# Separate x + hW buffers in the ring for the layer-norm phase, deeper prefetch of variances, reordered start-up, and an on-chip broadcast of the first block's r row

A Trainium2 kernel in raw Bass, reviewed for correctness before it was run.

## The reference

~~~python
import numpy as np
import jax
import jax.numpy as jnp
def _softmax(x, axis=-1):
    return jax.nn.softmax(x, axis=axis)
def _gelu(x):
    return jax.nn.gelu(x, approximate=True)
def _silu(x):
    return jax.nn.silu(x)
def _sigmoid(x):
    return jax.nn.sigmoid(x)
def _layernorm(x, axis=-1, eps=1e-5):
    m = jnp.mean(x, axis=axis, keepdims=True)
    v = jnp.var(x, axis=axis, keepdims=True)
    return (x - m) / jnp.sqrt(v + eps)
def _scatter_add(tgt, idx, src, axis=0):
    return tgt.at[idx].add(src)
def _segment_sum(src, seg, n):
    return jax.ops.segment_sum(src, seg, n)
kernel_name = 'mk_adj_preln_d1_adj_256_60d84c'
def setup_inputs(seed: int = 0):
    np.random.seed(seed)
    _w = jnp.asarray
    def _rec_inputs():
        import jax
        import jax.numpy as jnp
        _gk = jax.random.key(seed)
        x = -0.0005207 + 1.001 * jax.random.normal(jax.random.fold_in(_gk, 1), (8192, 256), jnp.float32)
        _a = jax.random.bernoulli(jax.random.fold_in(_gk, 2), 0.00390625, (8192, 8192))
        adj = _a.astype(jnp.int32)
        return x, adj
    x, adj = _rec_inputs()
    def _L0_gnn_setup():
        import jax, jax.numpy as jnp
        import numpy as np
        NEG_INF = -9000000000000000.0
        key = jax.random.key(seed)
        k1, k2, k3, k4 = jax.random.split(key, 4)
        N, F = (8192, 256)
        node = jax.random.normal(k1, (N, F), dtype=jnp.float32)
        adj = jax.random.randint(k2, (N, N), 0, 2, dtype=jnp.int32)
        W = jax.random.normal(k3, (F, F), dtype=jnp.float32) * (1.0 / np.sqrt(F))
        a = jax.random.normal(k4, (2 * F, 1), dtype=jnp.float32) * (1.0 / np.sqrt(F))
        return {'node': node, 'adj': adj, 'W': W, 'a': a}
    _L0_gnn_all = _L0_gnn_setup()
    _L0_gnn_in = {k: v for k, v in _L0_gnn_all.items() if k in ('W', 'a', )}
    del _L0_gnn_all
    return {
        "x": x,
        "adj": adj,
        "L0_gnn_W": _L0_gnn_in["W"],
        "L0_gnn_a": _L0_gnn_in["a"],
    }
def reference(x, adj, L0_gnn_W, L0_gnn_a):
    import jax
    import jax.numpy as jnp
    def _L0_gnn_ref(node, adj, W, a):
        import jax, jax.numpy as jnp
        import numpy as np
        NEG_INF = -9000000000000000.0
        h = node @ W
        Fdim = W.shape[0]
        s1 = h @ a[:Fdim, 0]
        s2 = h @ a[Fdim:, 0]
        e = jax.nn.leaky_relu(s1[:, None] + s2[None, :], negative_slope=0.01)
        e = jnp.where(adj > 0, e, jnp.float32(NEG_INF))
        att = jax.nn.softmax(e, axis=1)
        return h + att @ node
    h = jnp.maximum(_layernorm(x, axis=-1), 0.0)
    x = x + _L0_gnn_ref(h, adj, L0_gnn_W, L0_gnn_a)
    return x
_drawn_inputs = setup_inputs
def setup_inputs(seed=0):
    import zlib
    import numpy as np
    out = dict(_drawn_inputs(seed))
    spreads = {}
    factors = {}
    for name, (base, spread) in spreads.items():
        noise = np.random.default_rng([zlib.crc32(name.encode()), seed]).standard_normal(out[name].shape)
        drawn = base * np.exp(spread * noise) if base else spread * noise
        out[name] = jnp.asarray(drawn.astype(out[name].dtype))
    for name, factor in factors.items():
        out[name] = (out[name] * factor).astype(out[name].dtype)
    return out
~~~

## The kernel before

This version passed the check below.

~~~python
from contextlib import ExitStack
import concourse.bass as bass
from concourse import mybir
P = 128
EPS = 1e-5
SLOPE = 0.01
TINY = 1e-30
ALU = mybir.AluOpType
ACT = mybir.ActivationFunctionType
AX_X = mybir.AxisListType.X
F32 = mybir.dt.float32
F32R = mybir.dt.float32r
I32 = mybir.dt.int32
def gat_layer(nc: bass.Bass, x: bass.AP, adj_t: bass.AP, w: bass.AP, a: bass.AP, out: bass.AP):
    N, F = x.shape
    T = N // P
    NB, _, _, IB = adj_t.shape
    TB = IB // P
    FD = F + 2
    KF = F // P
    G = 4
    XS = 4
    NG = T // G
    NI = NG // XS
    PG = G // 2
    U = 8
    Q = T // U
    HS = 4
    LS = 2
    assert TB == 8 and G * F == IB and PG == 2 and NI >= 3 and Q >= 3
    x_t = x.rearrange("(t p) f -> p t f", p=P)
    out_t = out.rearrange("(t p) f -> p t f", p=P)
    adj_flat = adj_t.rearrange("b t p i -> p (b t) i")
    r_dram = nc.dram_tensor("r_rows", [T, P], F32, kind="Internal").ap()
    with ExitStack() as ctx:
        def sb(name, shape, dt):
            return ctx.enter_context(nc.sbuf_tensor(name, shape, dt))
        def sem(name):
            return ctx.enter_context(nc.semaphore(name))
        node_hi = sb("node_hi", [P, T, FD], F32R)
        node_lo = sb("node_lo", [P, T, F], F32R)
        ring = sb("ring", [P, U, IB], I32)
        w_buf = sb("w_buf", [P, LS, IB], F32)
        p_hi = sb("p_hi", [P, HS, IB], F32R)
        p_lo = sb("p_lo", [P, LS, IB], F32R)
        r_buf = sb("r_buf", [P, 2, IB], F32)
        wx = sb("wx", [P, KF, FD], F32)
        acc = sb("acc", [P, TB, FD], F32)
        f1 = sb("f1", [P, T], F32)
        f2 = sb("f2", [P, T], F32)
        neg_f1 = sb("neg_f1", [P, T], F32)
        s_cols = sb("s_cols", [P, T, 2], F32)
        tmp = sb("tmp", [P, 2, T], F32)
        ident = sb("ident", [P, P], F32)
        s2_max = sb("s2_max", [P, 2], F32)
        stats = sb("stats", [P, G, 6], F32)
        rstd = sb("rstd", [P, 2, G], F32)
        shift = sb("shift", [P, 2, G], F32)
        nrm = sb("nrm", [P, 8, G], F32)
        denom = sb("denom", [P, 2, TB], F32)
        psum = ctx.enter_context(nc.psum_tensor("psum", [P, 8, 512], F32))
        ring_f = ring[:, :, :].bitcast(F32)
        ones = node_hi[:, :, F:FD]
        xg = [ring_f[:, s, :].rearrange("p (k f) -> p k f", f=F) for s in range(XS)]
        node = [w_buf[:, 0, :].rearrange("p (k f) -> p k f", f=F), w_buf[:, 1, :].rearrange("p (k f) -> p k f", f=F),
                acc[:, 0:G, 0:F], acc[:, G:2 * G, 0:F]]
        node_t = [r_buf[:, 0, 0:2 * F], r_buf[:, 0, 2 * F:4 * F]]
        a_row = r_buf[:, 1, 0:2 * F].rearrange("p (s f) -> p s f", s=2)
        products = r_buf[:, 0, :].rearrange("p (n f) -> p n f", f=F)
        r_turned = r_buf[0:T, 1, 0:P]
        r_cols = tmp[:, 1, :]
        mean_diff, mean_sum, squares, square_diff, var_eps, std, rs0, newton = (nrm[:, n, :] for n in range(8))
        s1, s2 = s_cols[:, :, 0], s_cols[:, :, 1]
        x_loaded = [sem(f"x_loaded{s}") for s in range(XS)]
        xh_stored = [sem(f"xh_stored{s}") for s in range(XS)]
        weights_loaded = sem("weights_loaded")
        ident_ready = sem("ident_ready")
        ones_ready = sem("ones_ready")
        wx_ready = sem("wx_ready")
        stats_done = sem("stats_done")
        moments_done = sem("moments_done")
        var_ready = sem("var_ready")
        std_ready = sem("std_ready")
        newton_done = sem("newton_done")
        norm_ready = sem("norm_ready")
        node_ready = sem("node_ready")
        hi_ready = sem("hi_ready")
        lo_ready = sem("lo_ready")
        turned = sem("turned")
        node_t_ready = sem("node_t_ready")
        h_ready = sem("h_ready")
        h_used = sem("h_used")
        s2_max_ready = sem("s2_max_ready")
        c_ready = sem("c_ready")
        arguments_ready = sem("arguments_ready")
        exps_ready = sem("exps_ready")
        factors_ready = sem("factors_ready")
        r_ready = sem("r_ready")
        row_loaded = [sem(f"row_loaded{slot}") for slot in range(2)]
        adj_loaded = [sem(f"adj_loaded{u}") for u in range(U // 2)]
        w_ready = sem("w_ready")
        t_ready = sem("t_ready")
        p_hi_ready = sem("p_hi_ready")
        p_lo_ready = sem("p_lo_ready")
        step_done = sem("step_done")
        acc_ready = sem("acc_ready")
        acc_free = sem("acc_free")
        denom_done = sem("denom_done")
        scaled = sem("scaled")
        acc_stored = sem("acc_stored")
        block = ctx.enter_context(nc.Block())
        @block.sync
        def _(sp):
            sp.dma_start(wx[:, :, 0:F], w.rearrange("(k p) n -> p k n", p=P)).then_inc(weights_loaded, 16)
            sp.dma_start(a_row, a.rearrange("(s n) o -> (s n o)", s=2).partition_broadcast(P)
                         .rearrange("p (s n) -> p s n", s=2)).then_inc(weights_loaded, 16)
            for s in range(XS):
                sp.dma_start(xg[s], x_t[:, s * G:(s + 1) * G, :]).then_inc(x_loaded[s], 16)
            for u in range(XS // 2, U // 2):
                sp.dma_start(ring[:, 2 * u:2 * u + 2, :], adj_flat[:, 2 * u:2 * u + 2, :]).then_inc(adj_loaded[u], 16)
            def store_xh(g, s):
                sp.wait_ge(h_used, 2 + (g + 1) * PG)
                sp.dma_start(out_t[:, bass.ts(g, G), :], xg[s]).then_inc(xh_stored[s], 16)
            with sp.Fori(0, NI - 1) as i:
                for s in range(XS):
                    store_xh(i * XS + s, s)
                    sp.wait_ge(xh_stored[s], 16 * (i + 1))
                    sp.dma_start(xg[s], x_t[:, bass.ts((i + 1) * XS + s, G), :]).then_inc(x_loaded[s], 16)
            for s in range(XS):
                store_xh((NI - 1) * XS + s, s)
            for u in range(XS // 2):
                for s in (2 * u, 2 * u + 1):
                    sp.wait_ge(xh_stored[s], 16 * NI)
                sp.dma_start(ring[:, 2 * u:2 * u + 2, :], adj_flat[:, 2 * u:2 * u + 2, :]).then_inc(adj_loaded[u], 16)
            with sp.Fori(1, NB * Q) as n:
                for u in range(U // 2):
                    sp.wait_ge(p_lo_ready, n * U + (2 * u + 2 - U))
                    sp.dma_start(ring[:, 2 * u:2 * u + 2, :],
                                 adj_flat[:, bass.ts(n * (U // 2) + u, 2), :]).then_inc(adj_loaded[u], 16)
        @block.gpsimd
        def _(pool):
            nc.gpsimd.memset(ident[:, :], 0.0).then_inc(ident_ready, 1)
            pool.wait_ge(ident_ready, 1)
            nc.gpsimd.affine_select(out=ident[:, :], in_=ident[:, :], compare_op=ALU.not_equal, fill=1.0, base=0,
                                    pattern=[[-1, P]], channel_multiplier=1).then_inc(ident_ready, 1)
            nc.gpsimd.memset(ones.bitcast(F32), 1.0).then_inc(ones_ready, 1)
            def low_node(g, s):
                pool.wait_ge(hi_ready, g + 1)
                pool.wait_ge(ones_ready, 1)
                nc.gpsimd.tensor_tensor(node_lo[:, bass.ts(g, G), :], node[s],
                                        node_hi[:, bass.ts(g, G), 0:F].bitcast(F32), ALU.subtract).then_inc(lo_ready, 1)
            with pool.Fori(0, NI) as i:
                for s in range(XS):
                    low_node(i * XS + s, s)
            pool.wait_ge(s2_max_ready, 1)
            nc.gpsimd.partition_all_reduce(s2_max[:, 1:2], s2_max[:, 0:1], P, bass.bass_isa.ReduceOp.max)\
                .then_inc(c_ready, 1)
            def load_row(b, slot):
                pool.dma_start(r_buf[:, slot, :], r_dram.rearrange("t p -> (t p)")[bass.ts(b, IB)].partition_broadcast(P))\
                    .then_inc(row_loaded[slot], 16)
            def add_out(b):
                pool.wait_ge(scaled, b + 1)
                pool.dma_start(out_t[:, bass.ts(b, TB), :], acc[:, :, 0:F], accum_op=ALU.add).then_inc(acc_stored, 16)
            pool.wait_ge(acc_free, TB)
            pool.dma_start(r_dram, r_turned).then_inc(acc_stored, 16)
            pool.wait_ge(acc_stored, 16)
            load_row(0, 0)
            load_row(1, 1)
            for s in range(XS):
                pool.wait_ge(xh_stored[s], 16 * NI)
            with pool.Fori(0, NB // 2 - 1) as i:
                for slot in range(2):
                    pool.wait_ge(w_ready, (2 * i + slot + 1) * T)
                    load_row(2 * i + slot + 2, slot)
                    add_out(2 * i + slot)
            add_out(NB - 2)
            add_out(NB - 1)
            pool.wait_ge(acc_stored, 16 * (NB + 1))
        @block.scalar
        def _(act):
            def root(g):
                act.wait_ge(var_ready, g + 1)
                nc.scalar.activation(std, var_eps, ACT.Sqrt).then_inc(std_ready, 1)
            def nodes(g, s):
                act.wait_ge(norm_ready, g + 1)
                for k in range(G):
                    nc.scalar.activation(node[s][:, k, :], xg[s][:, k, :], ACT.Relu, bias=shift[:, s % 2, k:k + 1],
                                         scale=rstd[:, s % 2, k:k + 1]).then_inc(node_ready, 1)
            def high_node(g, s):
                act.wait_ge(node_ready, (g + 1) * G)
                nc.scalar.activation(node_hi[:, bass.ts(g, G), 0:F], node[s], ACT.Copy).then_inc(hi_ready, 1)
            def copy_turned(g, pair):
                act.wait_ge(turned, g * PG + pair + 1)
                nc.scalar.activation(node_t[pair], psum[:, pair, :], ACT.Copy).then_inc(node_t_ready, 1)
            def group(g, s, ahead):
                copy_turned(g, 0)
                if ahead >= 1:
                    act.wait_ge(lo_ready, g)
                    nodes(g + 1, (s + 1) % XS)
                if ahead >= 2:
                    root(g + 2)
                copy_turned(g, 1)
                if ahead >= 1:
                    high_node(g + 1, (s + 1) % XS)
            act.wait_ge(wx_ready, KF * 2)
            root(0)
            nodes(0, 0)
            high_node(0, 0)
            root(1)
            act.wait_ge(lo_ready, 1)
            with act.Fori(0, NI - 1) as i:
                for s in range(XS):
                    group(i * XS + s, s, 2)
            for s in range(XS):
                group((NI - 1) * XS + s, s, XS - 1 - s)
            act.wait_ge(arguments_ready, 2)
            nc.scalar.activation(f1[:, :], tmp[:, 0, :], ACT.Exp).then_inc(exps_ready, 1)
            nc.scalar.activation(f2[:, :], tmp[:, 0, :], ACT.Exp, scale=SLOPE).then_inc(exps_ready, 1)
            nc.scalar.activation(r_cols, r_cols, ACT.Exp, scale=SLOPE - 1.0).then_inc(exps_ready, 1)
            act.wait_ge(factors_ready, 3)
            def weights(step, jt, k, row, free=True):
                if free:
                    act.wait_ge(t_ready, step - 1)
                nc.scalar.activation(w_buf[:, k % LS, :], r_buf[:, row, :], ACT.Relu, bias=neg_f1[:, bass.ts(jt, 1)],
                                     scale=f2[:, bass.ts(jt, 1)]).then_inc(w_ready, 1)
            def high(step, k, free=True):
                act.wait_ge(t_ready, step + 1)
                if free:
                    act.wait_ge(step_done, step - (HS - 1))
                nc.scalar.activation(p_hi[:, k % HS, :], ring_f[:, k, :], ACT.Relu).then_inc(p_hi_ready, 1)
            def take_out(b):
                for it in range(TB):
                    if it < TB - 1:
                        act.wait_ge(acc_ready, b * (TB - 1) + it + 1)
                    else:
                        act.wait_ge(step_done, (b + 1) * T)
                    if it == 0:
                        act.wait_ge(acc_stored, 16 * (b + 1))
                    nc.scalar.activation(acc[:, it, :], psum[:, it, 0:FD], ACT.Copy).then_inc(acc_free, 1)
            def block_of_rows(b, row, first=False):
                act.wait_ge(row_loaded[row], (b // 2 + 1) * 16 if first else (b - row + 2) * 8)
                weights(b * T, 0, 0, row, not first)
                for k in range(U):
                    weights(b * T + k + 1, k + 1, k + 1, row, not first or k >= 1)
                    high(b * T + k, k, not first or k >= HS)
                    if k == 1 and not first:
                        take_out(b - 1)
                with act.Fori(1, Q - 1) as q:
                    for k in range(U):
                        weights(b * T + q * U + k + 1, q * U + k + 1, k + 1, row)
                        high(b * T + q * U + k, k)
                for k in range(U):
                    if k < U - 1:
                        weights(b * T + (T - U) + k + 1, T - U + k + 1, k + 1, row)
                    high(b * T + (T - U) + k, k)
            block_of_rows(0, 0, first=True)
            block_of_rows(1, 1)
            with act.Fori(1, NB // 2) as i:
                block_of_rows(i * 2, 0)
                block_of_rows(i * 2 + 1, 1)
            take_out(NB - 1)
        @block.vector
        def _(dve):
            dve.wait_ge(weights_loaded, 32)
            for k in range(KF):
                for s in range(2):
                    nc.vector.tensor_tensor_reduce(out=products[:, 2 * k + s, :], in0=wx[:, k, 0:F], in1=a_row[:, s, :], scale=1.0,
                                                   scalar=0.0, op0=ALU.mult, op1=ALU.add,
                                                   accum_out=wx[:, k, F + s:F + s + 1]).then_inc(wx_ready, 1)
            nc.vector.memset(s2_max[:, :], 0.0).then_inc(h_used, 2)
            def variance(g, s, loaded):
                dve.wait_ge(x_loaded[s], loaded)
                for k in range(G):
                    last = nc.vector.bn_stats(stats[:, k, :], xg[s][:, k, :])
                last.then_inc(stats_done, 1)
                dve.wait_ge(stats_done, g + 1)
                nc.vector.tensor_tensor(mean_diff, stats[:, :, 1], stats[:, :, 4], ALU.subtract)
                nc.vector.tensor_tensor(mean_sum, stats[:, :, 1], stats[:, :, 4], ALU.add)
                nc.vector.tensor_tensor(squares, stats[:, :, 2], stats[:, :, 5], ALU.add).then_inc(moments_done, 1)
                dve.wait_ge(moments_done, g * 2 + 1)
                nc.vector.scalar_tensor_tensor(out=square_diff, in0=mean_diff, scalar=0.25, in1=mean_diff,
                                               op0=ALU.mult, op1=ALU.mult)
                nc.vector.tensor_scalar(squares, squares, 1.0 / F, EPS, ALU.mult, ALU.add).then_inc(moments_done, 1)
                dve.wait_ge(moments_done, g * 2 + 2)
                nc.vector.tensor_tensor(var_eps, squares, square_diff, ALU.add).then_inc(var_ready, 1)
            def scales(g, s):
                dve.wait_ge(std_ready, g + 1)
                nc.vector.reciprocal(rs0, std).then_inc(newton_done, 1)
                dve.wait_ge(newton_done, g * 4 + 1)
                nc.vector.scalar_tensor_tensor(out=newton, in0=rs0, scalar=-0.5, in1=rs0, op0=ALU.mult,
                                               op1=ALU.mult).then_inc(newton_done, 1)
                dve.wait_ge(newton_done, g * 4 + 2)
                nc.vector.tensor_tensor(newton, newton, var_eps, ALU.mult).then_inc(newton_done, 1)
                dve.wait_ge(newton_done, g * 4 + 3)
                nc.vector.scalar_tensor_tensor(out=rstd[:, s % 2, :], in0=newton, scalar=1.5, in1=rs0, op0=ALU.add,
                                               op1=ALU.mult).then_inc(newton_done, 1)
                dve.wait_ge(newton_done, g * 4 + 4)
                nc.vector.scalar_tensor_tensor(out=shift[:, s % 2, :], in0=mean_sum, scalar=-0.5,
                                               in1=rstd[:, s % 2, :], op0=ALU.mult, op1=ALU.mult)\
                    .then_inc(norm_ready, 1)
            def take_h(g, s, pair):
                banks = slice(4 + 2 * pair, 6 + 2 * pair)
                dve.wait_ge(h_ready, g * PG + pair + 1)
                nc.vector.tensor_copy(s_cols[:, bass.ts(g * PG + pair, 2), :], psum[:, banks, F:FD])
                nc.vector.tensor_tensor(xg[s][:, 2 * pair:2 * pair + 2, :], psum[:, banks, 0:F],
                                        xg[s][:, 2 * pair:2 * pair + 2, :], ALU.add).then_inc(h_used, 1)
            variance(0, 0, 16)
            scales(0, 0)
            variance(1, 1, 16)
            scales(1, 1)
            with dve.Fori(0, NI - 1) as i:
                for s in range(XS):
                    variance(i * XS + s + 2, (s + 2) % XS, 16 * (i + (1 if s + 2 < XS else 2)))
                    take_h(i * XS + s, s, 0)
                    scales(i * XS + s + 2, (s + 2) % XS)
                    take_h(i * XS + s, s, 1)
            for s in range(XS):
                g = (NI - 1) * XS + s
                if s + 2 < XS:
                    variance(g + 2, s + 2, 16 * NI)
                take_h(g, s, 0)
                if s + 2 < XS:
                    scales(g + 2, s + 2)
                take_h(g, s, 1)
            dve.wait_ge(h_used, 2 + NG * PG)
            nc.vector.tensor_reduce(s2_max[:, 0:1], s2, AX_X, ALU.max).then_inc(s2_max_ready, 1)
            dve.wait_ge(c_ready, 1)
            nc.vector.tensor_scalar(tmp[:, 0, :], s2, s2_max[:, 1:2], None, ALU.subtract).then_inc(arguments_ready, 1)
            nc.vector.tensor_scalar(tmp[:, 1, :], s1, s2_max[:, 1:2], 0.0, ALU.add, ALU.max)\
                .then_inc(arguments_ready, 1)
            dve.wait_ge(exps_ready, 3)
            nc.vector.tensor_scalar(neg_f1[:, :], f1[:, :], -0.5, None, ALU.mult).then_inc(factors_ready, 1)
            nc.vector.tensor_scalar(f2[:, :], f2[:, :], 0.5, None, ALU.mult).then_inc(factors_ready, 1)
            nc.vector.tensor_scalar(f1[:, :], f1[:, :], 0.5, None, ALU.mult).then_inc(factors_ready, 1)
            dve.wait_ge(r_ready, 1)
            nc.vector.tensor_copy(r_turned, psum[0:T, 0, 0:P]).then_inc(acc_free, TB)
            dve.wait_ge(factors_ready, 3)
            def masked(step, jt, k, loaded):
                dve.wait_ge(w_ready, step + 1)
                if k % 2 == 0:
                    dve.wait_ge(adj_loaded[k // 2], loaded)
                nc.vector.scalar_tensor_tensor(out=ring_f[:, k, :], in0=w_buf[:, k % LS, :],
                                               scalar=f1[:, bass.ts(jt, 1)], in1=ring[:, k, :], op0=ALU.add,
                                               op1=ALU.min).then_inc(t_ready, 1)
            def low(step, k, free=True):
                dve.wait_ge(p_hi_ready, step + 1)
                if free:
                    dve.wait_ge(step_done, step - (LS - 1))
                nc.vector.scalar_tensor_tensor(out=p_lo[:, k % LS, :], in0=ring_f[:, k, :], scalar=0.0,
                                               in1=p_hi[:, k % HS, :].bitcast(F32), op0=ALU.max, op1=ALU.subtract)\
                    .then_inc(p_lo_ready, 1)
            def normalise(b):
                dve.wait_ge(acc_free, (b + 2) * TB)
                nc.vector.tensor_scalar(denom[:, 0, :], acc[:, :, F], TINY, None, ALU.max).then_inc(denom_done, 1)
                dve.wait_ge(denom_done, 2 * b + 1)
                nc.vector.reciprocal(denom[:, 1, :], denom[:, 0, :]).then_inc(denom_done, 1)
                dve.wait_ge(denom_done, 2 * b + 2)
                for it in range(TB):
                    last = nc.vector.tensor_scalar(acc[:, it, 0:F], acc[:, it, 0:F], denom[:, 1, it:it + 1], None,
                                                   ALU.mult)
                last.then_inc(scaled, 1)
            def block_of_rows(b, first):
                masked(b * T, 0, 0, 16 * (b * Q + 1))
                for k in range(U):
                    turn = b * Q + (2 if k == U - 1 else 1)
                    masked(b * T + k + 1, k + 1, (k + 1) % U, 16 * turn)
                    low(b * T + k, k, not first or k >= LS)
                    if k == 3 and not first:
                        normalise(b - 1)
                with dve.Fori(1, Q - 1) as q:
                    for k in range(U):
                        turn = b * Q + q + (2 if k == U - 1 else 1)
                        masked(b * T + q * U + k + 1, q * U + k + 1, (k + 1) % U, 16 * turn)
                        low(b * T + q * U + k, k)
                for k in range(U):
                    if k < U - 1:
                        masked(b * T + (T - U) + k + 1, T - U + k + 1, k + 1, 16 * (b * Q + Q))
                    low(b * T + (T - U) + k, k)
            block_of_rows(0, True)
            with dve.Fori(1, NB) as b:
                block_of_rows(b, False)
            normalise(NB - 1)
        @block.tensor
        def _(pe):
            pe.wait_ge(ident_ready, 2)
            pe.wait_ge(wx_ready, KF * 2)
            def turn_pair(g, s, pair):
                pe.wait_ge(node_ready, g * G + 2 * pair + 2)
                for n in range(2 * KF):
                    k, kf = 2 * pair + n // KF, n % KF
                    last = nc.tensor.transpose(psum[:, pair, n * P:(n + 1) * P], node[s][:, k, kf * P:(kf + 1) * P],
                                               ident[:, :])
                last.then_inc(turned, 1)
            def product(g, pair):
                pe.wait_ge(node_t_ready, g * PG + pair + 1)
                pe.wait_ge(h_used, g * PG + pair + 1)
                for n in range(2 * KF):
                    k, kf = n // KF, n % KF
                    last = nc.tensor.matmul(psum[:, 4 + 2 * pair + k, 0:FD], node_t[pair][:, n * P:(n + 1) * P],
                                            wx[:, kf, :], start=(kf == 0), stop=(kf == KF - 1))
                last.then_inc(h_ready, 1)
            turn_pair(0, 0, 0)
            with pe.Fori(0, NI - 1) as i:
                for s in range(XS):
                    turn_pair(i * XS + s, s, 1)
                    product(i * XS + s, 0)
                    turn_pair(i * XS + s + 1, (s + 1) % XS, 0)
                    product(i * XS + s, 1)
            for s in range(XS):
                g = (NI - 1) * XS + s
                turn_pair(g, s, 1)
                product(g, 0)
                if s + 1 < XS:
                    turn_pair(g + 1, s + 1, 0)
                product(g, 1)
            pe.wait_ge(exps_ready, 3)
            nc.tensor.transpose(psum[0:T, 0, 0:P], r_cols, ident[:, :]).then_inc(r_ready, 1)
            pe.wait_ge(ones_ready, 1)
            pe.wait_ge(lo_ready, NG)
            def step(b, n, jt, k, first=False, last=False):
                hi, lo = (v[:, bass.ts(jt, 1), :].rearrange("p o f -> p (o f)") for v in (node_hi, node_lo))
                def high_products(it):
                    if first:
                        pe.wait_ge(acc_free, b * TB + it + 1)
                    p = p_hi[:, k % HS, it * P:(it + 1) * P]
                    nc.tensor.matmul(psum[:, it, 0:FD], p, hi, start=first, stop=False)
                    nc.tensor.matmul(psum[:, it, 0:F], p, lo, start=False, stop=False)
                def low_product(it):
                    return nc.tensor.matmul(psum[:, it, 0:FD], p_lo[:, k % LS, it * P:(it + 1) * P], hi, start=False,
                                            stop=last)
                pe.wait_ge(p_hi_ready, n + 1)
                if last:
                    pe.wait_ge(p_lo_ready, n + 1)
                    for it in range(TB):
                        high_products(it)
                        low_product(it).then_inc(acc_ready if it < TB - 1 else step_done, 1)
                    return
                for it in range(TB):
                    high_products(it)
                pe.wait_ge(p_lo_ready, n + 1)
                for it in range(TB):
                    mm = low_product(it)
                mm.then_inc(step_done, 1)
            with pe.Fori(0, NB) as b:
                for k in range(U):
                    step(b, b * T + k, k, k, first=(k == 0))
                with pe.Fori(1, Q - 1) as q:
                    for k in range(U):
                        step(b, b * T + q * U + k, q * U + k, k)
                for k in range(U):
                    step(b, b * T + (T - U) + k, T - U + k, k, last=(k == U - 1))
def kernel(x, adj, L0_gnn_W, L0_gnn_a):
    import numpy as np
    import concourse.bacc as bacc
    from concourse.bass_utils import run_bass_kernel_spmd
    nodes, feats = x.shape
    block_rows = 1024
    nb, t = nodes // block_rows, nodes // P
    arrays = {
        "x": np.ascontiguousarray(x),
        "adj_t": np.ascontiguousarray(np.asarray(adj).reshape(nb, block_rows, t, P).transpose(0, 2, 3, 1)),
        "w": np.ascontiguousarray(L0_gnn_W),
        "a": np.ascontiguousarray(L0_gnn_a),
    }
    nc = bacc.Bacc("TRN2", target_bir_lowering=False, num_devices=1, dynamic_dma_scratch_size=8192)
    args = [nc.dram_tensor(name, v.shape, mybir.dt.from_np(v.dtype), kind="ExternalInput").ap()
            for name, v in arrays.items()]
    out = nc.dram_tensor("out", (nodes, feats), F32, kind="ExternalOutput").ap()
    gat_layer(nc, *args, out)
    r = run_bass_kernel_spmd(nc, [arrays], core_ids=[0])
    return r.results[0]["out"]
~~~

## The change

The first phase now keeps x in ring slots 0–3 and writes x + hW to slots 4–7, so the next x group can load while the sum is still being stored. Each sum also goes to an internal DRAM tensor as well as to `out`. The Vector engine computes variances one step earlier, and the first x load and variance run ahead of the weight work. For block 0 the r row no longer makes a DRAM round trip: TensorE broadcasts it with one-hot columns of the identity, and VectorE copies it into `r_buf` slot 0.

~~~diff
--- before.py
+++ after.py
@@ -60,9 +60,11 @@
         denom = sb("denom", [P, 2, TB], F32)
         psum = ctx.enter_context(nc.psum_tensor("psum", [P, 8, 512], F32))
         ring_f = ring[:, :, :].bitcast(F32)
         ones = node_hi[:, :, F:FD]
+        xh_dram = nc.dram_tensor("x_plus_hw", [N, F], F32, kind="Internal").ap().rearrange("(t p) f -> p t f", p=P)
         xg = [ring_f[:, s, :].rearrange("p (k f) -> p k f", f=F) for s in range(XS)]
+        xh = [ring_f[:, XS + s, :].rearrange("p (k f) -> p k f", f=F) for s in range(XS)]
         node = [w_buf[:, 0, :].rearrange("p (k f) -> p k f", f=F), w_buf[:, 1, :].rearrange("p (k f) -> p k f", f=F),
                 acc[:, 0:G, 0:F], acc[:, G:2 * G, 0:F]]
         node_t = [r_buf[:, 0, 0:2 * F], r_buf[:, 0, 2 * F:4 * F]]
         a_row = r_buf[:, 1, 0:2 * F].rearrange("p (s f) -> p s f", s=2)
@@ -110,28 +112,34 @@
         acc_stored = sem("acc_stored")
         block = ctx.enter_context(nc.Block())
         @block.sync
         def _(sp):
+            sp.dma_start(xg[0], x_t[:, 0:G, :]).then_inc(x_loaded[0], 16)
             sp.dma_start(wx[:, :, 0:F], w.rearrange("(k p) n -> p k n", p=P)).then_inc(weights_loaded, 16)
             sp.dma_start(a_row, a.rearrange("(s n) o -> (s n o)", s=2).partition_broadcast(P)
                          .rearrange("p (s n) -> p s n", s=2)).then_inc(weights_loaded, 16)
-            for s in range(XS):
+            for s in range(1, XS):
                 sp.dma_start(xg[s], x_t[:, s * G:(s + 1) * G, :]).then_inc(x_loaded[s], 16)
-            for u in range(XS // 2, U // 2):
-                sp.dma_start(ring[:, 2 * u:2 * u + 2, :], adj_flat[:, 2 * u:2 * u + 2, :]).then_inc(adj_loaded[u], 16)
             def store_xh(g, s):
                 sp.wait_ge(h_used, 2 + (g + 1) * PG)
-                sp.dma_start(out_t[:, bass.ts(g, G), :], xg[s]).then_inc(xh_stored[s], 16)
-            with sp.Fori(0, NI - 1) as i:
+                sp.dma_start(out_t[:, bass.ts(g, G), :], xh[s]).then_inc(xh_stored[s], 16)
+                sp.dma_start(xh_dram[:, bass.ts(g, G), :], xh[s]).then_inc(xh_stored[s], 16)
+            def next_group(i, s, before=True):
+                store_xh(i * XS + s, s)
+                if before:
+                    sp.wait_ge(xh_stored[(s - 1) % XS], 32 * (i + (1 if s else 0)))
+                sp.dma_start(xg[s], x_t[:, bass.ts((i + 1) * XS + s, G), :]).then_inc(x_loaded[s], 16)
+            for s in range(XS):
+                next_group(0, s, before=(s > 0))
+            with sp.Fori(1, NI - 1) as i:
                 for s in range(XS):
-                    store_xh(i * XS + s, s)
-                    sp.wait_ge(xh_stored[s], 16 * (i + 1))
-                    sp.dma_start(xg[s], x_t[:, bass.ts((i + 1) * XS + s, G), :]).then_inc(x_loaded[s], 16)
+                    next_group(i, s)
             for s in range(XS):
                 store_xh((NI - 1) * XS + s, s)
-            for u in range(XS // 2):
-                for s in (2 * u, 2 * u + 1):
-                    sp.wait_ge(xh_stored[s], 16 * NI)
+            for u in range(U // 2):
+                if u >= XS // 2:
+                    for s in (2 * u - XS, 2 * u + 1 - XS):
+                        sp.wait_ge(xh_stored[s], 32 * NI)
                 sp.dma_start(ring[:, 2 * u:2 * u + 2, :], adj_flat[:, 2 * u:2 * u + 2, :]).then_inc(adj_loaded[u], 16)
             with sp.Fori(1, NB * Q) as n:
                 for u in range(U // 2):
                     sp.wait_ge(p_lo_ready, n * U + (2 * u + 2 - U))
@@ -160,15 +168,14 @@
                     .then_inc(row_loaded[slot], 16)
             def add_out(b):
                 pool.wait_ge(scaled, b + 1)
                 pool.dma_start(out_t[:, bass.ts(b, TB), :], acc[:, :, 0:F], accum_op=ALU.add).then_inc(acc_stored, 16)
-            pool.wait_ge(acc_free, TB)
+            pool.wait_ge(acc_free, 1)
             pool.dma_start(r_dram, r_turned).then_inc(acc_stored, 16)
             pool.wait_ge(acc_stored, 16)
-            load_row(0, 0)
             load_row(1, 1)
             for s in range(XS):
-                pool.wait_ge(xh_stored[s], 16 * NI)
+                pool.wait_ge(xh_stored[s], 32 * NI)
             with pool.Fori(0, NB // 2 - 1) as i:
                 for slot in range(2):
                     pool.wait_ge(w_ready, (2 * i + slot + 1) * T)
                     load_row(2 * i + slot + 2, slot)
@@ -201,13 +208,13 @@
                     root(g + 2)
                 copy_turned(g, 1)
                 if ahead >= 1:
                     high_node(g + 1, (s + 1) % XS)
-            act.wait_ge(wx_ready, KF * 2)
             root(0)
             nodes(0, 0)
+            root(1)
             high_node(0, 0)
-            root(1)
+            act.wait_ge(wx_ready, KF * 2)
             act.wait_ge(lo_ready, 1)
             with act.Fori(0, NI - 1) as i:
                 for s in range(XS):
                     group(i * XS + s, s, 2)
@@ -237,9 +244,12 @@
                     if it == 0:
                         act.wait_ge(acc_stored, 16 * (b + 1))
                     nc.scalar.activation(acc[:, it, :], psum[:, it, 0:FD], ACT.Copy).then_inc(acc_free, 1)
             def block_of_rows(b, row, first=False):
-                act.wait_ge(row_loaded[row], (b // 2 + 1) * 16 if first else (b - row + 2) * 8)
+                if first:
+                    act.wait_ge(acc_free, TB)
+                else:
+                    act.wait_ge(row_loaded[row], (b + row) * 8)
                 weights(b * T, 0, 0, row, not first)
                 for k in range(U):
                     weights(b * T + k + 1, k + 1, k + 1, row, not first or k >= 1)
                     high(b * T + k, k, not first or k >= HS)
@@ -260,14 +270,8 @@
                 block_of_rows(i * 2 + 1, 1)
             take_out(NB - 1)
         @block.vector
         def _(dve):
-            dve.wait_ge(weights_loaded, 32)
-            for k in range(KF):
-                for s in range(2):
-                    nc.vector.tensor_tensor_reduce(out=products[:, 2 * k + s, :], in0=wx[:, k, 0:F], in1=a_row[:, s, :], scale=1.0,
-                                                   scalar=0.0, op0=ALU.mult, op1=ALU.add,
-                                                   accum_out=wx[:, k, F + s:F + s + 1]).then_inc(wx_ready, 1)
             nc.vector.memset(s2_max[:, :], 0.0).then_inc(h_used, 2)
             def variance(g, s, loaded):
                 dve.wait_ge(x_loaded[s], loaded)
                 for k in range(G):
@@ -301,27 +305,35 @@
             def take_h(g, s, pair):
                 banks = slice(4 + 2 * pair, 6 + 2 * pair)
                 dve.wait_ge(h_ready, g * PG + pair + 1)
                 nc.vector.tensor_copy(s_cols[:, bass.ts(g * PG + pair, 2), :], psum[:, banks, F:FD])
-                nc.vector.tensor_tensor(xg[s][:, 2 * pair:2 * pair + 2, :], psum[:, banks, 0:F],
+                nc.vector.tensor_tensor(xh[s][:, 2 * pair:2 * pair + 2, :], psum[:, banks, 0:F],
                                         xg[s][:, 2 * pair:2 * pair + 2, :], ALU.add).then_inc(h_used, 1)
             variance(0, 0, 16)
+            dve.wait_ge(weights_loaded, 32)
+            for k in range(KF):
+                for s in range(2):
+                    nc.vector.tensor_tensor_reduce(out=products[:, 2 * k + s, :], in0=wx[:, k, 0:F], in1=a_row[:, s, :], scale=1.0,
+                                                   scalar=0.0, op0=ALU.mult, op1=ALU.add,
+                                                   accum_out=wx[:, k, F + s:F + s + 1]).then_inc(wx_ready, 1)
             scales(0, 0)
             variance(1, 1, 16)
             scales(1, 1)
+            variance(2, 2, 16)
             with dve.Fori(0, NI - 1) as i:
                 for s in range(XS):
-                    variance(i * XS + s + 2, (s + 2) % XS, 16 * (i + (1 if s + 2 < XS else 2)))
                     take_h(i * XS + s, s, 0)
                     scales(i * XS + s + 2, (s + 2) % XS)
+                    variance(i * XS + s + 3, (s + 3) % XS, 16 * (i + (1 if s + 3 < XS else 2)))
                     take_h(i * XS + s, s, 1)
             for s in range(XS):
                 g = (NI - 1) * XS + s
-                if s + 2 < XS:
-                    variance(g + 2, s + 2, 16 * NI)
+                dve.wait_ge(xh_stored[s], 32 * (NI - 1))
                 take_h(g, s, 0)
                 if s + 2 < XS:
                     scales(g + 2, s + 2)
+                if s + 3 < XS:
+                    variance(g + 3, s + 3, 16 * NI)
                 take_h(g, s, 1)
             dve.wait_ge(h_used, 2 + NG * PG)
             nc.vector.tensor_reduce(s2_max[:, 0:1], s2, AX_X, ALU.max).then_inc(s2_max_ready, 1)
             dve.wait_ge(c_ready, 1)
@@ -332,9 +344,12 @@
             nc.vector.tensor_scalar(neg_f1[:, :], f1[:, :], -0.5, None, ALU.mult).then_inc(factors_ready, 1)
             nc.vector.tensor_scalar(f2[:, :], f2[:, :], 0.5, None, ALU.mult).then_inc(factors_ready, 1)
             nc.vector.tensor_scalar(f1[:, :], f1[:, :], 0.5, None, ALU.mult).then_inc(factors_ready, 1)
             dve.wait_ge(r_ready, 1)
-            nc.vector.tensor_copy(r_turned, psum[0:T, 0, 0:P]).then_inc(acc_free, TB)
+            nc.vector.tensor_copy(r_turned, psum[0:T, 0, 0:P]).then_inc(acc_free, 1)
+            dve.wait_ge(r_ready, 2)
+            nc.vector.tensor_copy(r_buf[:, 0, :].rearrange("p (o n) -> p o n", o=2), psum[:, 4:6, :])\
+                .then_inc(acc_free, TB - 1)
             dve.wait_ge(factors_ready, 3)
             def masked(step, jt, k, loaded):
                 dve.wait_ge(w_ready, step + 1)
                 if k % 2 == 0:
@@ -414,8 +429,13 @@
                     turn_pair(g + 1, s + 1, 0)
                 product(g, 1)
             pe.wait_ge(exps_ready, 3)
             nc.tensor.transpose(psum[0:T, 0, 0:P], r_cols, ident[:, :]).then_inc(r_ready, 1)
+            pe.wait_ge(acc_free, 1)
+            for it in range(TB):
+                last = nc.tensor.matmul(psum[:, 4 + it // 4, (it % 4) * P:(it % 4 + 1) * P],
+                                        ident[0:T, it:it + 1].to_broadcast([T, P]), r_turned, start=True, stop=True)
+            last.then_inc(r_ready, 1)
             pe.wait_ge(ones_ready, 1)
             pe.wait_ge(lo_ready, NG)
             def step(b, n, jt, k, first=False, last=False):
                 hi, lo = (v[:, bass.ts(jt, 1), :].rearrange("p o f -> p (o f)") for v in (node_hi, node_lo))
~~~

## The check

The check is the build for the chip, then a run in the instruction-level simulator with its race detector on. The run must end, and the outputs must be finite and agree with the reference within bounds. The ways it can end:

A. it passes
B. a data race: two accesses to the same memory (SBUF, PSUM or DRAM) that nothing orders, a PSUM bank conflict among them
C. a semaphore race: a wait that different increments can meet, or an increment or clear that is not ordered with a wait and can change what the wait sees
D. deadlock or hang: instructions wait on each other for ever, whether the build finds the cycle, the simulator stops, or the run times out
E. NaN or inf turns up in an output or on the way
F. wrong values: finite, but they differ from the reference by more than the check allows
G. a read of memory that was never written or still holds another tile's data, or an access out of bounds
H. the build refuses the kernel: no space, an operand or instruction that the hardware rules do not allow, or a check of the builder such as low-precision accumulation
I. the chip stops the program with an error

## The review, before the run

Numbers: T=64, NB=8, TB=8, NG=16, NI=4, XS=4, Q=8.

**Row broadcast and `r_buf` slot 1 (least trust).** `r_turned` is `r_buf[0:T, 1, 0:P]`, which lies inside slot 1.
- VectorE writes it and raises `acc_free` to 1. Two engines go on from that one increment.
- TensorE does `pe.wait_ge(acc_free, 1)`, then eight matmuls with `r_turned` as the moving operand, and raises `r_ready` to 2.
- GpSimd does `pool.wait_ge(acc_free, 1)`, stores `r_turned` to `r_dram`, waits for `acc_stored` 16, and issues `load_row(1, 1)`.
- That load writes all of `r_buf[:, 1, :]`, including partitions 0–63, columns 0–127, which the matmuls read.
- Between the fork and this DMA, GpSimd waits only on its own store. The matmuls' completion shows in `r_ready` 2 and then `acc_free` 8, and GpSimd waits on neither. Its `xh_stored` waits come after the load and concern other work.

In the old version the only other reader of `r_turned` was the store, and `acc_stored` covered it. The new TensorE reader has no such edge. The DMA round trip may usually take longer than the matmuls, but time is not an order. Waiting for `acc_free` ≥ TB before `load_row(1, 1)` would close it.

**`xh[s]` reuse.** `take_h(g)` overwrites group g−4's sum.
- For g = 4..11, VectorE has already passed `variance(g+2)`. SP issued that x load after `next_group` for group g−3 had waited for both stores of group g−4.
- For g = 12..15, `dve.wait_ge(xh_stored[s], 32 * (NI - 1))` asks for 96, which is three groups of two stores. Safe.

**`xg[s]` reuse.** The reload follows `h_used` ≥ 2+2(g+1). That implies both `take_h` calls and, through `h_ready`, `node_t_ready` and `node_ready`, ScalarE's reads. Safe.

**`xh_stored`.** Two stores add 32 per group, so the final value is 128 = 32·NI. Every wait is a multiple of 32 that only both complete stores can meet. The next increments on a slot come after the wait. Safe.

**Adjacency preload.** Slots 0–3 load after `h_used` 34. Slots 4–7 wait for `xh_stored` 128 on the matching pair. `adj_loaded` still gets 16 per turn. Safe.

**Variance pipeline.** `scales(g+2)` precedes `variance(g+3)`, so single-buffered `mean_sum`, `var_eps` and `std` are consumed first. `x_loaded` targets are right: s=0 wants 16(i+1), s≥1 wants 16(i+2), and the tail wants 64. Groups stay ascending, so `moments_done` and `newton_done` counts hold.

**Deadlock.** `root(g+2)` needs `variance(g+2)`, done in iteration g−1 or in the prologue. That needs only `take_h(g-2)` finished. No cycle.

**`products` and `node_t`.** Both use `r_buf` slot 0. ScalarE's moved wait on `wx_ready` 4 still precedes `copy_turned(0, 0)`. Safe.

**PSUM banks 4 and 5.** The new matmuls follow the last `take_h`. Step 0's `it`=4 and 5 need `acc_free` ≥ 5, which only the copy's increment of 7 supplies. Several `start=True` matmuls share a bank, but none accumulates. The Trainium skill's PSUM page says that flag clears status bits, not data. All 1024 columns are written before the copy.

**Row counts.** Slot 0 receives rows 2, 4, 6 (16, 32, 48) and slot 1 rows 1, 3, 5, 7 (16..64). `(b + row) * 8` gives exactly these. Block 0 waits for `acc_free` 8.

**Layout and numerics.** One-hot column `it` selects row `it` of `r_turned`, so column it·128+n holds r[it·128+n], the same as the old `load_row(0, 0)`. K=64 matches on both operands, both fp32. `xh_dram` is written and never read, which is wasteful but harmless.

Chances: A 11%, B 81%, C 2%, D 1%, E 0.5%, F 1.5%, G 1%, H 1.5%, I 0.5%.

Forecast: B.

## The result

The version failed with a data race.

~~~text
RaceCondition: Single-core race (core 0)
WRITE(r_buf) without proper synchronization with prior op READ(r_buf) which is PE instruction #265, but this WRITE is only synchronized with PE instructions through #257. The current op is SDMA packets on SWDGE queue 0 (qPoolDynamic) engines 0,1,2,3,4,5,6,7,8,9,10,11,12,13,14,15 (#1 on engine 0).
Prior Instruction I-2909 :  PE Matmult out=[dt.float32@psum_set+2944:[[4096, 128], [1, 128]]] in=[dt.float32@r_buf_set+1024:[[2048, 64], [1, 128]], dt.float32@ident_set+7:[[128, 64], [0, 128]]] start_tensor_calc=True stop_tensor_calc=True tile_size=(64, 128) tile_position=(0, 0)  update:S[r_ready]++1
Current Instruction I-365 :  PL DMACopy wait:S[acc_stored]>=16 out=[dt.float32@r_buf_set+1024:[[2048, 128], [1, 1024]]] in=[dt.float32@r_rows_set+1024:[[0, 128], [1, 1024]]] queue=qPoolDynamic mode=Copy oob_is_err=True cce_op=AluOpType.bypass single_packet=False ant_dge_precooked=False  update:S[row_loaded1]+=16
~~~

## The repair

A later version passed the same check. Against the failing version:

~~~diff
--- before.py
+++ after.py
@@ -172,6 +172,7 @@
             pool.wait_ge(acc_free, 1)
             pool.dma_start(r_dram, r_turned).then_inc(acc_stored, 16)
             pool.wait_ge(acc_stored, 16)
+            pool.wait_ge(r_ready, 2)
             load_row(1, 1)
             for s in range(XS):
                 pool.wait_ge(xh_stored[s], 32 * NI)
~~~

## Why

The bytes at issue are `r_turned = r_buf[0:T, 1, 0:P]`, which lies inside slot 1 of `r_buf`. The change gives these bytes a new reader, the eight TensorE matmuls that broadcast the first row. The writer that follows, `load_row(1, 1)`, does not wait for them.

Order of events:

- TensorE runs the transpose into PSUM bank 0 and raises `r_ready` to 1.
- VectorE waits for that, copies the result into `r_turned` and raises `acc_free` to 1.
- From there two engines go on independently. TensorE passes `pe.wait_ge(acc_free, 1)` and runs eight matmuls with `r_turned` as the moving operand. Only the last one raises `r_ready`, to 2.
- GpSimd passes `pool.wait_ge(acc_free, 1)`, stores `r_turned` to `r_dram`, passes `pool.wait_ge(acc_stored, 16)` and issues `load_row(1, 1)`. That DMA overwrites the whole slot on all 128 partitions.

The `acc_stored` wait orders the load after the store's read of the same bytes. Nothing orders it after the matmuls' reads.

The tool's numbers agree with the code. The first phase issues 16 groups × (2 × 4 transposes + 2 × 4 matmuls) = 256 TensorE instructions. The transpose of `r_cols` is then #257 and the eight matmuls are #258 to #265.

GpSimd's knowledge of TensorE comes through `acc_free` 1, hence through `r_ready` 1, so "this WRITE is only synchronized with PE instructions through #257". The instruction named, #265, is the `it` = 7 matmul. It reads `ident_set+7`, and its output offset 2944 is 5 × 512 + 3 × 128, the fourth 128-column strip of bank 5. The overlap shows in the patterns: the read is 64 partitions × 128 columns from `r_buf_set+1024`, and the write is 128 partitions × 1024 columns from the same offset.

Two edits combine. The matmuls are new readers, and GpSimd's wait went from `pool.wait_ge(acc_free, TB)` to `pool.wait_ge(acc_free, 1)`. The lower value suffices for the store. It does not suffice for the overwrite that follows two lines later.

The repair is one line, `pool.wait_ge(r_ready, 2)`, directly before `load_row(1, 1)`. `r_ready` has exactly two increments, the transpose and the eighth matmul, so 2 can only mean that the eighth matmul has completed. The Trainium skill's TensorE page says that matmuls start and end in program order, so the other seven are covered too. This is a real ordering edge, not a silenced check.

It adds no cycle. Between the transpose and that matmul, TensorE waits only for the VectorE copy behind `acc_free` 1, and for nothing from GpSimd after this point. The repair contains no other line, and the version with it passed.

Waiting for `acc_free` ≥ `TB` at the same place should also work, because the copy that brings it to 8 follows `dve.wait_ge(r_ready, 2)`. That was not run.

The report does not show whether the DMA overlapped the matmuls in simulated time, nor whether any value came out wrong. It shows only that the order is not guaranteed.

## On a chip

The missing edge is real, by the code: if the load landed early, the matmuls would read part of row 1 instead of row 0's pieces, and block 0 would get finite wrong weights. The Trainium skill's DMA page gives about 2 µs of fixed cost per transfer, and the store must complete before the load starts, so the short matmuls would probably finish first. No chip run is shown, and nothing guarantees that timing.

## The review in hindsight

The forecast was right, and the place trusted least was the place that failed. The deciding step was to treat the `acc_free` increment to 1 as a fork, list every reader of `r_turned` after it, and ask which wait of GpSimd covers each one. The store was covered by `acc_stored`, and the matmuls by nothing. The review also saw that the old version had no such second reader.

Its proposed cure, a wait for `acc_free` ≥ TB before the load, differs from the repair. It is a stronger wait that also covers the row copy, and it was not run.

One side remark is loose. Under deadlock the review says that `variance(g+2)` "needs only `take_h(g-2)` finished". That is what the x load needs from VectorE; SP also waits there for the stores of group g−3. In VectorE's code order, `variance(g+2)` also stands behind `take_h(g-1, ..., 0)` and `scales(g+1)` in iteration g−1. The conclusion holds, because both depend on ScalarE work no later than `root(g+1)` in its iteration g−1, which does not wait for `variance(g+2)`, and the later version passed.

## What to carry to other kernels

When a change adds a reader of a buffer, find the next write to those bytes and check that the writer waits, directly or through other waits, on the new reader's own completion, not merely on the event that released it. When a wait is lowered because its first consumer needs less, check every later access on that engine that relied on the old value. A DMA that waits on an earlier DMA's completion is ordered by that wait after the transfer and whatever the transfer itself was ordered after, not after another engine that reads the same source, however long the transfers take.
